# A change to a kernel

A Trainium2 kernel in Tile. Each change is traced through the code before it is run; then its result is given, and at the end why.

## The inputs

From the reference program:

~~~python
kernel_name = 'mk_adaln_ffn_d4_seqx_r4_0d8495'
~~~

The reference program's inputs, by name, type and shape:

~~~text
x: float32 [2, 1024, 256]
cond_1024: float32 [2, 256]
mask_SxS_bk0: bool [1024, 1024]
L0_cond_weight: float32 [256, 256]
L0_ffn_gate_w: float32 [256, 32]
L0_ffn_shared_gate_w: float32 [256, 512]
L0_ffn_shared_up_w: float32 [256, 512]
L0_ffn_shared_down_w: float32 [512, 256]
L0_ffn_routed_gate_w: float32 [32, 256, 512]
L0_ffn_routed_up_w: float32 [32, 256, 512]
L0_ffn_routed_down_w: float32 [32, 512, 256]
L1_cond_Wq: float32 [256, 256]
L1_cond_Wk: float32 [256, 256]
L1_cond_Wv: float32 [256, 256]
L1_cond_Wt: float32 [256, 256]
L1_cond_Wo: float32 [256, 256]
L1_ffn_sim_matrix: float32 [256, 16]
L1_ffn_gates: float32 [16]
L1_ffn_q_proj: float32 [16, 256, 128]
L1_ffn_k_proj: float32 [16, 256, 128]
L1_ffn_v_proj: float32 [16, 256, 128]
L1_ffn_o_proj: float32 [16, 128, 256]
L2_cond_W_router: float32 [8, 512]
L2_cond_router_bias: float32 [8]
L2_cond_s_w1: float32 [2, 512, 256]
L2_cond_s_w3: float32 [2, 512, 256]
L2_cond_s_w2: float32 [2, 256, 512]
L2_cond_r_w1: float32 [8, 256, 256]
L2_cond_r_w2: float32 [8, 256, 256]
L2_ffn_gate_W: float32 [8, 256]
L2_ffn_w1_e: float32 [8, 256, 1024]
L2_ffn_w3_e: float32 [8, 256, 1024]
L2_ffn_w2_e: float32 [8, 1024, 256]
L2_ffn_w1_s: float32 [8, 256, 128]
L2_ffn_w3_s: float32 [8, 256, 128]
L2_ffn_w2_s: float32 [8, 128, 256]
L3_cond_router_W: float32 [512, 8]
L3_cond_router_bias: float32 [8]
L3_cond_w1: float32 [256, 512]
L3_cond_w3: float32 [256, 512]
L3_cond_w2: float32 [512, 256]
L3_cond_W1e: float32 [8, 256, 256]
L3_cond_W2e: float32 [8, 256, 256]
L3_ffn_Wg: float32 [256, 16]
L3_ffn_W1: float32 [16, 256, 512]
L3_ffn_b1: float32 [16, 512]
L3_ffn_W2: float32 [16, 512, 256]
L3_ffn_b2: float32 [16, 256]
~~~

## The kernel

This version passes the check below. Parts that the changes do not touch are left out, as marked.

~~~python
from contextlib import ExitStack
from itertools import chain
import concourse.bass as bass
import concourse.tile as tile
from concourse import mybir
from concourse._compat import with_exitstack
from concourse.masks import make_identity
F32 = mybir.dt.float32
I32 = mybir.dt.int32
U32 = mybir.dt.uint32
U8 = mybir.dt.uint8
BF16 = mybir.dt.bfloat16
AF = mybir.ActivationFunctionType
ALU = mybir.AluOpType
AX = mybir.AxisListType
PSUM = bass.MemoryType.PSUM
DRAM = bass.MemoryType.DRAM
P = 128
D = 256
DR = D + 2
S = 1024
N = 2048
NT = N // P
# ... lines 24 to 29 stand in the diff
class Ctx:
    pass
class Ring:
    def __init__(self, t, n):
        self.t, self.n, self.i, self.held = t, n, 0, set()
    def take(self, m=1, hold=None):
        while self.i + m > self.n or self.held & set(range(self.i, self.i + m)):
            self.i = self.i + 1 if self.i + m < self.n else 0
        i, self.i = self.i, self.i + m
        if hold is not None:
            self.held |= set(range(i, i + m))
            hold += range(i, i + m)
        return self.t[:, i * 1024:(i + m) * 1024]
# ... lines 43 to 45 left out
class Sets:
    def __init__(self, t):
        self.t, self.c = t, {}
    def tile(self, shape, dtype, name, tag):
        i = self.c.get(tag, 0)
        self.c[tag] = i + 1
        j = 2 * ("ew1", "ew3", "ew2").index(tag) + i % 2
        ap = self.t[:, j * 2048:(j + 1) * 2048]
        if dtype != F32:
            ap = ap.bitcast(dtype)
        if len(shape) == 3:
            ap = ap.rearrange("p (a b) -> p a b", b=shape[2])
        return ap
# ... lines 59 to 65 stand in the diff
    make_identity(nc, k.ident)
    k.ones = cp.tile([P, P], F32, name="ones")
    nc.vector.memset(k.ones, 1.0)
    k.before = cp.tile([P, P], F32, name="before")
    nc.gpsimd.affine_select(out=k.before, in_=k.ones, compare_op=ALU.is_ge, fill=0.0,
                            base=-1, pattern=[[1, P]], channel_multiplier=-1)
# ... lines 72 to 76 left out
    nc.gpsimd.affine_select(out=k.hm, in_=k.ones[:, 0:8], compare_op=ALU.is_ge, fill=0.0,
                            base=0, pattern=[[-16, 8]], channel_multiplier=1)
    nc.gpsimd.affine_select(out=k.hm, in_=k.hm, compare_op=ALU.is_ge, fill=0.0,
                            base=15, pattern=[[16, 8]], channel_multiplier=-1)
    ii = k.zero.bitcast(I32)[:, 0:CAP]
    nc.gpsimd.iota(ii, pattern=[[1, CAP]], base=0, channel_multiplier=0)
    k.iota = cp.tile([P, CAP], F32, name="iota")
# ... lines 84 to 87 left out
    nc.gpsimd.iota(it, pattern=[[P, NT]], base=0, channel_multiplier=1)
    k.tok = cp.tile([P, NT], F32, name="tok")
# ... lines 90 to 108 left out
def _consts1(k, cp):
# ... lines 110 to 112 left out
    nc.gpsimd.affine_select(out=k.sel, in_=k.sel, compare_op=ALU.is_equal, fill=0.0,
                            base=0, pattern=[[-1, 16], [0, P]], channel_multiplier=1)
# ... lines 115 to 131 left out
    ixf = pool.tile([P, NT, 8], F32, name=name + "_ixf", tag="ixf")
# ... lines 133 to 138 left out
def _one_hot(k, pool, ixf, n, E, name, tag=None):
    oh = pool.tile([P, NT, E], F32, name=name, tag=tag or name)
# ... lines 141 to 150 left out
def _route(k, pool, psum, M, cum, E, T, nslots, nsets, name):
# ... lines 152 to 159 left out
    cs = pool.tile([P, E], F32, name=name + "_cs", tag="r_cs")
# ... lines 161 to 168 left out
    end = pool.tile([P, E], F32, name=name + "_end", tag="r_end")
    nc.vector.tensor_tensor_scan(end, k.ones[:, 0:E], nt, 0.0, ALU.mult, ALU.add)
    base = pool.tile([P, E], F32, name=name + "_base", tag="r_base")
    nc.vector.tensor_sub(base, end, nt)
    nc.vector.tensor_scalar_mul(base, base, float(T))
    pos = pool.tile([P, NT, E], F32, name=name + "_pos", tag="r_pos")
# ... lines 175 to 178 left out
    of = pool.tile([P, nslots], F32, name=name + "_of", tag="r_of")
# ... lines 180 to 187 left out
    eid = pool.tile([1, nslots], I32, name=name + "_eid", tag="r_eid")
    nc.vector.tensor_copy(eid, ef)
    used = pool.tile([1, 1], I32, name=name + "_used", tag="r_used")
    nc.vector.tensor_copy(used, end[0:1, E - 1:E])
    return pos, eid, of, used
def _rows_of(k, pool, oh, pos, E, name, tag=None):
    nc = k.nc
    t = pool.tile([P, NT, E], F32, name=name + "_w", tag="rt")
    nc.vector.tensor_mul(t, oh, pos)
    f = pool.tile([P, NT], F32, name=name + "_f", tag="r_f")
    nc.vector.tensor_reduce(f, t, AX.X, ALU.add)
# ... lines 199 to 204 stand in the diff
                                                              mybir.DependencyReason.DATA))
class Rows:
    def __init__(self, k, ap, zero):
        self.k, self.ap, self.n = k, ap, 0
        self.old, self.new, self.read = [], [], [i.ins.name for i in zero]
    def begin(self):
        self.n += 1
        self.old, self.new, self.read = self.read, [], []
    def scatter(self, rows, idx, ref=None, **end):
        k = self.k
        i = k.nc.gpsimd.indirect_dma_start(out=self.ap, out_offset=bass.IndirectOffsetOnAxis(ap=idx, axis=0),
                                           in_=rows, in_offset=None, **end)
        group = "%s%d" % (self.ap.tensor.name, self.n)
        k.tc.declare_no_dep(i.ins, group=group, reason="rows of their own")
# ... lines 219 to 223 left out
    def paced(self, rows, idxs):
        todo = [(rows[:, t, :], idx[:, t:t + 1]) for t in range(NT) for idx in idxs]
        return [lambda ref=None, a=a: self.scatter(*a, ref) for a in todo]
    def load(self, dst, src):
        i = self.k.nc.sync.dma_start(dst, src)
        _after(self.k, i, self.new)
        self.read.append(i.ins.name)
        return i
class Lead:
    def __init__(self, k, routing, at, per):
        self.k, self.at, self.per = k, at, per
        self.n, self.sends, self.made, self.late = 0, [], None, max(at)
        self.parts = routing(self)
        while 0 in self.at:
            self.part()
    def part(self):
        self.at = self.at[1:]
        next(self.parts, None)
# ... lines 242 to 247 stand in the diff
                    self.sends.pop(0)()
        elif self.n > self.late:
            for _ in range(min(self.per, len(self.sends))):
                self.sends.pop(0)(mul)
    def finish(self):
        while self.sends:
# ... lines 254 to 261 stand in the diff
    return k.nc.sync.dma_start(dst.rearrange("(p r) d -> p r d", p=P).rearrange("p (m r) d -> p m (r d)", r=n),
                               _bc(src.rearrange("p r d -> p (r d)"), 1, [P, m, n * d]))
def _token_major(k, psum, src, t, ref=None):
    ps = psum.tile([P, 2, P], F32, name="ps_tm", tag="t", bufs=2)
    for c in range(2):
        i = k.nc.tensor.transpose(ps[:, c, :], src[:, c, t * P:(t + 1) * P], k.ident)
        if ref is not None:
            _behind(k, i, ref)
    return ps.rearrange("p c d -> p (c d)")
def _channel_major(k, psum, rows, ref=None, made=None):
    ps = psum.tile([P, 2, P], F32, name="ps_cm", tag="t", bufs=2)
# ... lines 273 to 282 left out
        ps = psum.tile([E, 4, P], F32, name="ps_gt", tag="t", bufs=2)
# ... lines 284 to 287 left out
    ps = psum.tile([P, TB], F32, name="ps_sp", tag="sp", bufs=2)
    k.nc.tensor.matmul(ps, k.sel[0:E, e, :], GT[0:E, tb * TB:(tb + 1) * TB], start=True, stop=True)
    return ps
def _layer0(k):
    nc, A, XT, HT, Xt, Ht = k.nc, k.A, k.XT, k.HT, k.Xt, k.Ht
    E, F, T, NOV = 32, 512, P, 21
    C = 96
    NS = E * C // T
# ... lines 296 to 302 left out
    def weights(src):
        ws = [k.ring.take().rearrange("p (c f) -> p c f", f=f) for f in (F, F, D)]
        for w, n in zip(ws, ("L0_r1", "L0_r3", "L0_r2")):
            sent.append(nc.sync.dma_start(w, A[n][src].rearrange("o (c p) f -> p (o c) f", p=P)))
        return ws
    units = [k.R[:, i * 1024:(i + 1) * 1024] for i in (*range(5, 20), 0, 1)] + \
        [XT[:, c, h * 1024:(h + 1) * 1024] for c in range(2) for h in range(2)] + [HT[:, c, 0:1024] for c in range(2)]
    ws = [[None] * 3 for _ in range(E)]
    kinds = [("L0_r1", F), ("L0_r3", F), ("L0_r2", D)]
    todo = [(e, j) for e in range(E) for j in range(3)]
    def ahead(free, ref=None):
# ... lines 314 to 321 left out
        rp = ctx.enter_context(tc_pool(k, "l0r", 1))
        pool = ctx.enter_context(tc_pool(k, "l0p", 2))
        psum = ctx.enter_context(tc_pool(k, "l0ps", 4, PSUM))
        warm = psum.tile([P, 4, P], F32, name="warm0", tag="mm")
        for _ in range(4):
# ... lines 327 to 334 left out
        hold = []
# ... lines 336 to 367 left out
        def stream(t, mm=None):
# ... lines 369 to 396 left out
        got = []
        shared(0, lead)
        rows, eid, nov, end = got
# ... lines 400 to 402 left out
        slots = Slots(k, pool, psum, ref=sent[-1])
# ... lines 404 to 432 left out
    k.ring.i = 7
# ... lines 434 to 445 left out
        k.ring.held = set(held)
        slots = Slots(k, pool, psum)
# ... lines 448 to 459 left out
        k.ring.i, k.ring.held = free[0], set(free[1])
    def rest(clear=False):
# ... lines 462 to 505 left out
    oh = _one_hot(k, pool, ixf, 0, E, name + "_oh", "s_oh")
# ... lines 507 to 518 left out
    w = pool.tile([P, NT, E], F32, name=name + "_w", tag="rt")
# ... lines 520 to 522 left out
    cs = pool.tile([P, E], F32, name=name + "_cs", tag="s_cs")
# ... lines 524 to 530 left out
    end = pool.tile([P, E], F32, name=name + "_end", tag="s_end")
    nc.vector.tensor_tensor_scan(end, k.ones[:, 0:E], nt, 0.0, ALU.mult, ALU.add)
    base = pool.tile([P, E], F32, name=name + "_base", tag="s_base")
# ... lines 534 to 547 left out
    rows = keep.tile([P, NT], U32, name=name + "_rows", tag="s_rows")
# ... lines 549 to 589 left out
    nc, A = k.nc, k.A
# ... lines 591 to 599 left out
        mm = pool.tile([P, S], U8, name="l1_mm", bufs=2)
# ... lines 601 to 610 left out
    nc.tensor.matmul(pd, k.ones, d1, start=True, stop=True)
# ... lines 612 to 654 left out
        E = 16
# ... lines 656 to 696 left out
    nc, (_, row) = k.nc, _layer1_sums(k)
# ... lines 698 to 702 left out
    nc, XT, Xt = k.nc, k.XT, k.Xt
    E, w = 16, k.w1
# ... lines 705 to 710 left out
        last = i
# ... lines 712 to 714 left out
        for _ in range(n):
# ... lines 716 to 748 left out
            ps = psum.tile([P, TB], F32, name=name, tag="mm")
# ... lines 750 to 862 left out
        hi = _inv_sqrt(nc, pool, hn, [P, 2], "s_hi")
# ... lines 864 to 868 left out
        ixf = pool.tile([P, 2, 8], F32, name="s_ixf")
# ... lines 870 to 938 left out
        col, rows = _layer1_sums(k)
# ... lines 940 to 942 left out
        W1, W3, _ = k.l2
# ... lines 944 to 971 left out
    nc, A, XT, HT = k.nc, k.A, k.XT, k.HT
# ... lines 973 to 1099 left out
    nc, A, XT, HT = k.nc, k.A, k.XT, k.HT
    E = 16
# ... lines 1102 to 1231 left out
def _logits(k, psum, pool, src, w, E, name, dst, func=None, bias=None):
    nc = k.nc
    ps = psum.tile([P, TB], F32, name="ps_lt", tag="mm")
# ... lines 1235 to 1243 left out
        nc.scalar.activation(lt, ps, func, bias=bias)
# ... lines 1245 to 1248 left out
def _behind(k, inst, ref):
    k.tc.add_manual_dep(inst.ins, ref.ins.name,
                        mybir.DependencyInfo(mybir.DependencyClass.NoSync,
                                             mybir.DependencyReason.SCHED_ONLY))
def _warm(k, psum, ref, n, **tile):
    ps = psum.tile([P, TB], F32, name="warm", **(tile or {"tag": "mm"}))
    for _ in range(n):
# ... lines 1256 to 1258 left out
        ref = i
    return ref
def _shared(k, pool, psum, X, tb, W1, W3, W2, nf, hook=None, mid=None):
    nc = k.nc
    cols = slice(tb * TB, (tb + 1) * TB)
    po = [psum.tile([P, 2, D], F32, name="spo%d" % i, tag="o", bufs=2) for i in range(2)]
    mul = None
    def end(f, a, mul, ref):
        for g in range(4):
            mm = nc.tensor.matmul(po[g // 2][:, g % 2, :], a[:, g * P:(g + 1) * P], W2[:, f, :],
                                  start=f == 0 and g % 2 == 0, stop=f == nf - 1,
                                  skip_group_check=True)
            if ref is not None:
                _behind(k, mm, ref)
        if hook:
            hook(f, mul, mm)
# ... lines 1275 to 1278 left out
        for ps, W in ((pg, W1), (pu, W3)):
# ... lines 1280 to 1289 left out
        mul = nc.vector.tensor_mul(a, sg, pu)
# ... lines 1291 to 1295 left out
    cols = slice(0, TB)
    po = [psum.tile([P, 2, D], F32, name="spo%d" % i, tag="o", bufs=2) for i in range(2)]
    todo, last = [], []
# ... lines 1299 to 1301 left out
        for ps, W in ((pg, W1), (pu, W3)):
# ... lines 1303 to 1308 left out
        mul = nc.vector.scalar_tensor_tensor(g, u, bias[:, 2 + n // 4, 0:1], g, ALU.add, ALU.mult)
# ... lines 1310 to 1315 left out
    for n, (f, a, mul) in enumerate(todo):
# ... lines 1317 to 1323 left out
def _back(k, psum, src, dst, t, ref=None):
    ps = psum.tile([P, 2, P], F32, name="ps_bk", tag="t", bufs=2)
# ... lines 1326 to 1331 left out
class Combine:
    def __init__(self, k, pool, psum, rows, dst, dstT, per, lead, nf):
        self.k, self.pool, self.psum, self.rows = k, pool, psum, rows
        self.dst, self.dstT, self.per, self.lead, self.nf = dst, dstT, per, lead, nf
        self.added, self.put = 0, 0
    def add(self, t, ref=None):
# ... lines 1338 to 1343 left out
        self.added = t + 1
# ... lines 1345 to 1355 left out
    def finish(self):
        for t in range(self.added, NT):
            self.add(t)
        for t in range(self.put, NT):
            i = _back(self.k, self.psum, self.dst, self.dstT, t)
        return i
def _name_rows(k, rows, ixf, base):
    k.nc.vector.tensor_scalar_add(rows[:, :, D], k.tok2, float(base))
    k.nc.vector.tensor_copy(rows[:, :, D + 1], ixf[:, :, 0])
class Tokens:
    def __init__(self, k, pool, psum, gate, dst, dstT, nf, next=None):
        self.k, self.pool, self.psum, self.gate = k, pool, psum, gate
        self.dst, self.dstT, self.next = dst, dstT, next
# ... lines 1369 to 1380 stand in the diff
                i = k.nc.vector.tensor_scalar_mul(d, y[:, n, :], g)
            else:
                i = k.nc.vector.scalar_tensor_tensor(d, y[:, n, :], g, d, ALU.mult, ALU.add)
            if ref is not None:
                _behind(k, i, ref)
        self.added = t + 1
    def back(self, t, ref=None):
        _back(self.k, self.psum, self.dst, self.dstT, t, ref)
        self.put = t + 1
    def hook(self, f, mul, mm):
        h, self.h = self.h, self.h + 1
        mul = self.mul = mul or self.mul
# ... lines 1393 to 1399 left out
    def pair(self):
        for t in range(self.added, min(self.added + 2, NT)):
            self.add(t)
        for t in range(self.put, self.added):
            self.back(t)
    def finish(self):
        while self.put < NT:
            self.pair()
def _slot_weights(k, eid, i, sets, E):
    nc, ns = k.nc, len(sets)
    e = nc.sync.value_load(eid[0:1, i:i + 1], min_val=0, max_val=E)
    new = {} if i < ns else {"cond": e < E}
    e = nc.s_assert_within(e, 0, E - 1, skip_runtime_bounds_check_because="at E the load is skipped")
    for t, a in sets[i % ns]:
        nc.sync.dma_start(t, a[bass.ds(e, 1)].rearrange("o (c p) f -> p (o c) f", p=P), **new)
    return [t for t, _ in sets[i % ns]]
# ... lines 1416 to 1424 stand in the diff
                _behind(self.k, self.load, self.ref)
    def rows(self, i, made=None):
        k, nc, pool = self.k, self.k.nc, self.pool
        self.fetch(i)
# ... lines 1429 to 1435 stand in the diff
            self.dst[i] = pool.tile([P, 1], U32, name="sdst", bufs=5)
            j = nc.vector.scalar_tensor_tensor(self.dst[i], xs[:, D:D + 1], -float(self.base), n,
                                               ALU.add, ALU.add)
# ... lines 1439 to 1451 stand in the diff
        self.turn(lo)
    def stage(self, insts):
        for i in insts:
            if self.last is not None:
                _behind(self.k, i, self.last)
        self.last = insts[-1]
    def fetch(self, i):
        if i < self.hi:
            self.slots.fetch(i)
    def turn(self, i):
        if i < self.hi:
            made = []
# ... lines 1464 to 1470 stand in the diff
        self.close()
        part = next(p)
        while part is not None:
            self.stage(part)
            self.part = part
            part = next(p)
        self.old = i, p
    def close(self):
        if self.old:
            i, p = self.old
            self.stage(next(p))
            self.slots.put(i, next(p))
            self.old = None
# ... lines 1484 to 1503 left out
        a = pool.tile([P, 4 * nh, P], F32, name="fa")
# ... lines 1505 to 1523 left out
class Split:
    def __init__(self, k, pool, psum, slots, F, hi):
        self.k, self.pool, self.psum, self.slots, self.F, self.n = k, pool, psum, slots, F, F // P
        self.hi = hi
        self.xT, self.last, self.old = {}, None, None
# ... lines 1529 to 1532 left out
        self.last = insts[-1]
    def product(self, name, xT, cols, j):
        ps = self.psum.tile([P, self.F], F32, name=name, tag="mm")
# ... lines 1536 to 1539 left out
    def turn(self, a):
        n, nc = self.n, self.k.nc
        pt = self.psum.tile([P, n, P], F32, name="fpt", tag="mm")
        self.stage([nc.tensor.transpose(pt[:, f, :], a[:, f * P:(f + 1) * P], self.k.ident)
                    for f in range(n)])
        aT = self.pool.tile([P, n, P], F32, name="faT", tag="fa")
        nc.vector.tensor_copy(aT[:, 0:n // 2], pt[:, 0:n // 2])
        nc.scalar.copy(aT[:, n // 2:], pt[:, n // 2:])
        return aT
    def end(self, i, aT, cols):
        n, nc = self.n, self.k.nc
        po = self.psum.tile([P, D], F32, name="fpo", tag="o", bufs=2)
        self.stage([nc.tensor.matmul(po[r, :], aT[:, f, r], w[2][:, f, :], start=f == 0,
                                     stop=f == n - 1, skip_group_check=True)
                    for f in range(n) for r, w in cols])
        y = self.pool.tile([P, D], F32, name="ys", bufs=4)
        nc.scalar.copy(y, po)
        self.slots.put(i, y)
    def slot(self, i, cols):
# ... lines 1559 to 1568 left out
        a = pool.tile([P, self.F], F32, name="fa", tag="sa")
        mul = nc.vector.tensor_mul(a, sg, pu)
# ... lines 1571 to 1575 left out
    def rows(self, i):
        if i >= self.hi:
            return
        for n in range(i, min(i + 3 if i else 4, self.hi)):
            self.slots.fetch(n)
        made = []
        self.xT[i] = self.slots.rows(i, made)
        self.stage(made)
    def finish(self):
        self.end(*self.old)
def _cond_moe(k, name, wr, bias, W1, W3, W2, nf, hold, R1, R2, gate_mult, final, lead, most, next=None):
    nc, A, XT, HT, Xt, Ht = k.nc, k.A, k.XT, k.HT, k.Xt, k.Ht
    rp, pool, psum = k.rp, k.pool, k.psum
# ... lines 1589 to 1597 stand in the diff
        _logits(k, psum, rp, XT, w, E, name, s, AF.Sigmoid, k.small[wr, "b"])
# ... lines 1599 to 1614 stand in the diff
        big = rp.tile([P, NT], F32, name=name + "_big", tag="big")
        nc.vector.tensor_single_scalar(big, den, 1e-9, ALU.is_gt)
        nc.vector.tensor_scalar_add(den, den, 1e-9)
        nc.vector.reciprocal(den, den)
        nc.vector.tensor_mul(den, den, big)
        nc.vector.tensor_scalar(big, big, -0.5, 0.5, ALU.mult, ALU.add)
        gate = []
        for n in range(2):
            nc.vector.tensor_mul(oh[n], oh[n], s)
            g = rp.tile([P, NT], F32, name=name + "_g%d" % n, tag="g%d" % n)
            nc.vector.tensor_reduce(g, oh[n], AX.X, ALU.add)
            nc.vector.tensor_mul(g, g, den)
            nc.vector.tensor_add(g, g, big)
# ... lines 1628 to 1633 stand in the diff
        else:
            po = _shared(k, pool, psum, XT, tb, W1, W3, W2, nf, hook, mid)
        for i in range(2):
            t = tb * 4 + i * 2
            if added():
                nc.vector.scalar_tensor_tensor(Ht[:, t:t + 2, :], po[i], final, Ht[:, t:t + 2, :],
# ... lines 1640 to 1646 stand in the diff
        lead_.hook(f, mul, mm)
    for tb in range(lead):
# ... lines 1649 to 1657 stand in the diff
    used = nc.values_load(used[0:1, 0:1], min_val=0, max_val=NS)
    slots(0, most)
# ... lines 1660 to 1667 stand in the diff
    c.there = NT
    k.ring.drop(hold)
    if next:
        next.finish(c)
    else:
        c.finish()
def _shared_pieces(k, F, hold):
    m = F // 512
    W1, W3 = (k.ring.take(m, hold).rearrange("p (c f) -> p c f", f=F) for _ in range(2))
    return W1, W3, k.ring.take(m, hold).rearrange("p (c f) -> p c f", f=D)
def _shared_loads(k, ws, *names):
    for w, n in zip(ws, names):
        _wload(k.nc, w, k.A[n])
def _shared_weights(k, n1, n3, n2, F, hold):
    ws = _shared_pieces(k, F, hold)
# ... lines 1683 to 1686 left out
def _layer2_ffn(k):
    nc, A, XT, HT, Xt, Ht = k.nc, k.A, k.XT, k.HT, k.Xt, k.Ht
    rp, pool, psum = k.rp, k.pool, k.psum
    E, F, T, NS, base = 8, 1024, P, 39, 4096
    hold = []
    shw = _shared_weights(k, "L2_w1s", "L2_w3s", "L2_w2s", F, hold)
    gw = k.small["L2_gw"]
    sets = []
# ... lines 1695 to 1698 left out
    def routing(lead):
        lg = rp.tile([P, NT, E], F32, name="l2f_lg", tag="lg")
        _logits(k, psum, rp, HT, gw, E, "l2f", lg)
        m8, ixf = _top(nc, rp, lg, E, "l2f")
        _name_rows(k, k.Hr, ixf, base)
        oh = [_one_hot(k, rp, ixf, n, E, "l2f_oh%d" % n, "oh%d" % n) for n in range(2)]
        M = rp.tile([P, NT, E], F32, name="l2f_M", tag="M")
# ... lines 1706 to 1708 left out
        pos, eid, of, used = _route(k, rp, psum, M, cum, E, T, NS, len(sets), "l2f")
        rows = [_rows_of(k, rp, oh[n], pos, E, "l2f_rows%d" % n, "rows%d" % n) for n in range(2)]
        k.x.begin()
        lead.sends = k.x.paced(k.Hr, rows)
# ... lines 1713 to 1718 left out
        gate = []
# ... lines 1720 to 1725 left out
        lead.made = gate, eid, of, used
# ... lines 1727 to 1732 left out
    lead = Lead(k, routing, (2, 4), 2)
    for tb in range(3):
        shared(tb, lead.hook)
    gate, eid, of, used = lead.finish()
    k.t.begin()
    by = Slots(k, pool, psum, of, base)
    def slots(lo, hi):
        series = Series(k, by, lo, hi)
# ... lines 1741 to 1754 left out
    k.ring.drop(hold)
    k.l3_hold = []
    k.l3 = _shared_weights(k, "L3_s1", "L3_s3", "L3_s2", 512, k.l3_hold)
    c.finish()
class Last:
    E, F = 16, 512
    K, PARTS = P, 32
    def __init__(self, k):
        self.k, E = k, self.E
# ... lines 1764 to 1772 stand in the diff
        self.val = rp.tile([P, NT], F32, name="l3f_val")
        self.z = rp.tile([P, 4, 2, self.K], BF16, name="l3f_z")
        self.cum = rp.tile([P, NT + 1, E], F32, name="l3f_cum")
        self.acc = rp.tile([P, NT, 7], F32, name="l3f_acc")
        self.ids = rp.tile([P, NT, 2, E], BF16, name="l3f_ids")
# ... lines 1778 to 1790 stand in the diff
        nc.vector.memset(self.acc, 0.0)
        for t in range(NT):
            c = sum((q + 1) * TB - max(t * P, q * TB) for q in range(t // 4, NB) if self.on_act(t))
            c -= P * sum(self.on_act(u) for u in range(4 * (t // 4) + 4) if u <= t)
            nc.gpsimd.memset(self.acc[:, t, 4:5], float(c))
        nc.vector.memset(self.z, 0.0)
        for side, at, v in ((0, self.E, 1.0), (1, self.E, -1.0)):
            nc.vector.memset(self.z[:, :, side, at:at + 1], v)
        for i in range(3):
            nc.vector.memset(self.z[:, :, 0, self.PARTS + 2 * i:self.PARTS + 2 * i + 1], 1.0)
            nc.vector.memset(self.z[:, :, 1, self.PARTS + 2 * i + 1:self.PARTS + 2 * i + 2], -1.0)
        nc.vector.memset(self.cum[:, 0, :], 0.0)
        nc.vector.tensor_scalar(self.down, k.iota[:, 0:self.E], -1.0, float(self.E), ALU.mult, ALU.add)
        nc.vector.tensor_scalar_add(self.th, k.iota[:, 0:NT], 1.0)
        nc.sync.dma_start(k.hx[:, D:2 * D].rearrange("(t p) d -> p t d", p=P), k.Xt)
        self.weights()
    def on_act(self, t):
        return t % 2 == 1
    def sides(self, q):
# ... lines 1810 to 1817 stand in the diff
        ts, cols = slice(4 * q, 4 * q + 4), slice(q * TB, (q + 1) * TB)
        got = {}
        def behind(i, ref):
# ... lines 1821 to 1827 stand in the diff
                    i = nc.tensor.matmul(ps[32 * j:32 * j + 32, :], k.small["L3_Wg"][:, c, :],
                                         k.HT[:, c, (4 * q + j) * P:(4 * q + j + 1) * P],
                                         start=c == 0, stop=c == 1, skip_group_check=True)
                    behind(i, mm)
            lt = got["lt"] = pool.tile([P, P], F32, name="l3f_lt")
            nc.scalar.copy(lt, ps)
        def top(mul, mm):
            pl = psum.tile([P, 4, 32], F32, name="l3f_pl", tag="mm")
            i = nc.tensor.transpose(pl.rearrange("p j r -> p (j r)"), got["lt"], k.ident)
            behind(i, mm)
# ... lines 1838 to 1851 left out
        def rows(mul, mm):
            oh, z, v, n = self.oh[:, ts, :], self.z, self.val[:, ts], self.PARTS
# ... lines 1854 to 1882 left out
        def beats(t):
            def unit(mul, mm):
                lo = max(t * P, q * TB)
                own = t >= 4 * q
                n = (q + 1) * TB - lo
                d = psum.tile([P, TB], F32, name="l3f_d", tag="mm")
                left, right = self.sides(t // 4)[0], self.sides(q)[1]
                i = nc.tensor.matmul(d[:, 0:n], left[:, (t % 4) * P:(t % 4 + 1) * P], right[:, TB - n:TB],
                                     start=True, stop=not own, skip_group_check=True)
                behind(i, mm)
# ... lines 1893 to 1899 stand in the diff
                                         accum_out=to)
                else:
                    i = nc.vector.scalar_tensor_tensor(w[:, 0:n], d[:, 0:n], 0.0,
# ... lines 1903 to 1939 stand in the diff
        nc.vector.tensor_reduce(rank, self.acc, AX.X, ALU.add)
        rank16 = k.rp.tile([P, NT], BF16, name="l3f_rank16")
        nc.vector.tensor_scalar_mul(rank16, rank, 0.5)
        ps = k.psum.tile([P, 2, 2, E], F32, name="l3f_pi", tag="t", bufs=2)
        for h in range(2):
            A = k.pool.tile([P, 8, CAP], BF16, name="l3f_A", tag="fa")
            nc.vector.tensor_tensor(A, _bc(k.iota16, 1, [P, 8, CAP]),
                                    _bc(rank16[:, 8 * h:8 * h + 8], 2, [P, 8, CAP]), ALU.is_equal)
# ... lines 1948 to 1953 left out
        self.src, self.dst, _ = self.numbers(ps[:, 0], E, "")
# ... lines 1955 to 1960 left out
        self.ref = _warm(k, k.psum, ref, 10)
        s, d, made = self.numbers(pg, 4, "g")
        self.src, self.dst = ([t[:, i:i + 1] for t, n in ((a, E), (b, 4)) for i in range(n)]
                              for a, b in ((self.src, s), (self.dst, d)))
# ... lines 1965 to 1974 left out
    def numbers(self, ps, n, name):
# ... lines 1976 to 1980 left out
        src = k.rp.tile([P, n], U32, name="l3f_src" + name)
# ... lines 1982 to 1984 left out
        dst = k.rp.tile([P, n], U32, name="l3f_dst" + name)
        return src, dst, nc.vector.tensor_copy(dst, t[2])
    def run(self):
        k, nc, E, F = self.k, self.k.nc, self.E, self.F
        pool, psum, b1 = k.pool, k.psum, k.small["L3_b1"]
        X = k.HT.rearrange("p c n -> p (c n)").rearrange("p (b f) -> p b f", f=2 * D)
# ... lines 1991 to 1993 left out
        def fetch(n):
            if n < len(order):
                i = order[n]
                at[i] = X[:, (n + 4) % 8, :]
                _gather(k, at[i], k.hx, self.src[i])
        def end(i, po, b2):
            y = pool.tile([P, D], F32, name="ys", bufs=4)
            nc.vector.tensor_tensor(y, po, b2, ALU.add)
            nc.vector.tensor_tensor(y, y, at[i][:, D:2 * D], ALU.add)
            s = nc.gpsimd.indirect_dma_start(
                out=k.out, out_offset=bass.IndirectOffsetOnAxis(ap=self.dst[i], axis=0),
                in_=y, in_offset=None, bounds_check=N - 1, oob_is_err=False)
            k.tc.declare_no_dep(s.ins, group="out", reason="rows of their own")
            k.tc.add_to_no_dep_group("out", s.ins)
            _after(k, s, self.outs)
# ... lines 2009 to 2023 left out
        def group(i, xT):
            ws = self.w[4 * i:4 * i + 4]
# ... lines 2026 to 2050 left out
        for n, i in enumerate(order):
            xT = pool.tile([P, 2, P], F32, name="xsT", bufs=3)
            nc.vector.tensor_copy(xT, _channel_major(k, psum, at[i], self.ref))
            if i < E:
                end(i, slot(i, xT), self.b2[:, i, :])
            else:
                end(i, group(i - E, xT), self.b2g[:, i - E, :])
                for e in range(4 * (i - E), 4 * (i - E) + 4):
                    k.ring.drop(self.w[e][2])
                self.weights()
# ... lines 2061 to 2067 stand in the diff
        return k.tc.tile_pool(name=name, bufs=bufs)
    return k.tc.tile_pool(name=name, bufs=bufs, space=space)
@with_exitstack
def kernel_body(ctx: ExitStack, tc: tile.TileContext, A, out):
    k = Ctx()
    k.tc, k.nc, k.A, k.out = tc, tc.nc, A, out
    nc = k.nc
    k.cp = ctx.enter_context(tc.tile_pool(name="const", bufs=1))
    mp = ctx.enter_context(tc.tile_pool(name="main", bufs=1))
    k.XT = mp.tile([P, 2, N], F32, name="XT")
    k.HT = mp.tile([P, 2, N], F32, name="HT")
    k.acc = mp.tile([P, NT * DR], F32, name="ACC")
    k.ACC = k.acc[:, 0:2 * N].rearrange("p (c s) -> p c s", s=N)
    k.Xr = mp.tile([P, NT, DR], F32, name="Xt")
    k.Xt = k.Xr[:, :, 0:D]
    k.R = mp.tile([P, 20 * 1024], F32, name="ring")
    k.ring = Ring(k.R, 20)
    k.sets = Sets(k.R)
    k.Hr = k.acc.rearrange("p (t d) -> p t d", d=DR)
    k.Ht = k.Hr[:, :, 0:D]
    k.zero = k.Hr[:, NT - 1, :]
    k.zeros = k.Hr[:, NT - 4:, :]
    _consts(k)
    dp = ctx.enter_context(tc.tile_pool(name="rows", bufs=1, space=DRAM))
# ... lines 2092 to 2097 stand in the diff
        _layer0(k)
    k.rp = ctx.enter_context(tc.tile_pool(name="route", bufs=1))
    k.psum = ctx.enter_context(tc.tile_pool(name="ps", bufs=4, space=PSUM))
    with tc.tile_pool(name="work", bufs=2) as k.pool:
# ... lines 2102 to 2158 left out
def kernel(**inputs):
# ... lines 2160 to 2165 left out
    arrays, A = {}, {}
    for name, a in _arrays({n: _np.asarray(v) for n, v in inputs.items()}).items():
        a = _np.ascontiguousarray(a)
        arrays[f"in_{name}"] = a
        A[name] = nc.dram_tensor(f"in_{name}", a.shape, _mybir.dt.from_np(a.dtype), kind="ExternalInput").ap()
# ... lines 2171 to 2175 left out
~~~

## The check

Each version is built for the chip and then run in the instruction-level simulator with its race detector on. The run must end, and the outputs must be finite and agree with the reference within bounds. A version can fail by a data race, a semaphore race, a deadlock, NaN or inf, wrong values, a read of memory that it has not written, or a refusal by the build. The simulator fills memory that was never written with NaN and refuses most reads of bytes that still belong to an earlier tile. Tile gives a tile its slot at its first write; tiles of one tag take their slots in the order in which the code first writes them, while other ready work may be reordered; a deadlock over slots is found when the kernel is built.

## Change 1, to the kernel above

~~~diff
--- before.py
+++ after.py
@@ -24,6 +24,7 @@
 TB = 512
 NB = N // TB
 CAP = 160
+FAR = 12
 NONE = 65536.0
 BIG = 3.4028234663852886e38
 OFF = 3.3895313892515355e38
@@ -59,7 +60,7 @@
 def _bc(ap, axis, shape):
     return ap.unsqueeze(axis).to_broadcast(shape)
 def _wload(nc, t, src):
-    nc.sync.dma_start(t, src.rearrange("(c p) f -> p c f", p=P))
+    return nc.sync.dma_start(t, src.rearrange("(c p) f -> p c f", p=P))
 def _consts(k):
     nc, cp = k.nc, k.cp
     k.ident = cp.tile([P, P], F32, name="ident")
@@ -199,6 +200,59 @@
     u = pool.tile([P, NT], U32, name=name, tag=tag or name)
     nc.vector.tensor_copy(u, f)
     return u
+def _split_rows(k, pool, oh, pos, E, name):
+    nc = k.nc
+    f = pool.tile([P, 2, NT], F32, name=name + "_pf")
+    for n in range(2):
+        t = pool.tile([P, NT, E], F32, name=name + "_w%d" % n, tag="rt")
+        nc.vector.tensor_mul(t, oh[n], pos)
+        nc.vector.tensor_reduce(f[:, n, :], t, AX.X, ALU.add)
+    u = pool.tile([P, 2, NT], U32, name=name + "_pu")
+    nc.vector.tensor_copy(u, f)
+    r = pool.tile([P, 2, NT], U32, name=name + "_pr")
+    nc.vector.tensor_single_scalar(r, u, P - 1, ALU.bitwise_and)
+    nc.vector.tensor_single_scalar(u, u, 7, ALU.logical_shift_right)
+    r16 = pool.tile([P, 2 * NT], BF16, name=name + "_r16")
+    s16 = pool.tile([P, 2 * NT], BF16, name=name + "_s16")
+    nc.vector.tensor_copy(r16, r.rearrange("p n t -> p (n t)"))
+    nc.vector.tensor_copy(s16, u.rearrange("p n t -> p (n t)"))
+    return r16, s16
+def _by_place(k, pool, r16, s16, nslots, room, name):
+    nc = k.nc
+    room = room.bitcast(BF16)
+    A = room[:, 0:2 * NT * P].rearrange("p (i r) -> p i r", r=P)
+    B = room[:, 2 * NT * P:2 * NT * (P + 2 * nslots)].rearrange("p (i c s) -> p i c s", c=2, s=nslots)
+    for i in range(0, 2 * NT, NT // 2):
+        w = slice(i, i + NT // 2)
+        nc.vector.tensor_tensor(A[:, w], _bc(k.iota16[:, 0:P], 1, [P, NT // 2, P]),
+                                _bc(r16[:, w], 2, [P, NT // 2, P]), ALU.is_equal)
+    for n in range(2):
+        w = slice(n * NT, n * NT + NT)
+        nc.vector.tensor_tensor(B[:, w, 1], _bc(k.iota16[:, 0:nslots], 1, [P, NT, nslots]),
+                                _bc(s16[:, w], 2, [P, NT, nslots]), ALU.is_equal)
+        nc.vector.tensor_tensor(B[:, w, 0], B[:, w, 1], _bc(k.th16, 2, [P, NT, nslots]), ALU.mult)
+        nc.vector.tensor_scalar_mul(B[:, w, 1], B[:, w, 1], k.lo[:, n:n + 1])
+    return A, B
+def _tokens_of(k, pool, psum, A, B, nslots, ref, name):
+    nc = k.nc
+    ps = psum.tile([P, 2, nslots], F32, name=name + "_pi", tag="mm")
+    for i in range(2 * NT):
+        mm = nc.tensor.matmul(ps.rearrange("p c s -> p (c s)"), A[:, i], B[:, i].rearrange("p c s -> p (c s)"),
+                              start=i == 0, stop=i == 2 * NT - 1)
+        _behind(k, mm, ref)
+        ref = mm
+    lo, n, a, z = (pool.tile([P, nslots], F32, name=name + "_n%d" % i) for i in range(4))
+    src, dst = (pool.tile([P, nslots], U32, name=name + x) for x in ("_src", "_dst"))
+    nc.vector.tensor_copy(lo, ps[:, 1, :])
+    nc.vector.tensor_scalar(z, ps[:, 0, :], 0.0, NONE, ALU.is_equal, ALU.mult)
+    nc.vector.scalar_tensor_tensor(a, ps[:, 0, :], float(P), lo, ALU.mult, ALU.add)
+    nc.vector.tensor_single_scalar(n, lo, float(P), ALU.is_ge)
+    nc.vector.scalar_tensor_tensor(a, n, -float(P), a, ALU.mult, ALU.add)
+    nc.vector.tensor_scalar(a, a, -float(P), 0.0, ALU.add, ALU.max)
+    nc.vector.tensor_copy(src, a)
+    nc.vector.scalar_tensor_tensor(n, a, 2.0, n, ALU.mult, ALU.add)
+    nc.vector.tensor_tensor(dst, n, z, ALU.add)
+    return src, dst
 def _after(k, inst, names):
     for n in names:
         k.tc.add_manual_dep(inst.ins, n, mybir.DependencyInfo(mybir.DependencyClass.Sync,
@@ -242,6 +296,7 @@
     def hook(self, f, mul, mm):
         self.n += 1
         if self.n in self.at:
+            self.mm = mm
             self.part()
             if not self.at:
                 for _ in range(min(self.per, len(self.sends))):
@@ -254,8 +309,8 @@
             self.sends.pop(0)()
         return self.made
 def _gather(k, rows, src, idx):
-    k.nc.gpsimd.indirect_dma_start(out=rows, out_offset=None, in_=src,
-                                   in_offset=bass.IndirectOffsetOnAxis(ap=idx, axis=0))
+    return k.nc.gpsimd.indirect_dma_start(out=rows, out_offset=None, in_=src,
+                                          in_offset=bass.IndirectOffsetOnAxis(ap=idx, axis=0))
 def _zero_rows(k, dst, src):
     n, d = src.shape[1], dst.shape[1]
     m = dst.shape[0] // P // n
@@ -1369,12 +1424,12 @@
         self.h = self.added = self.put = self.there = 0
         self.done = None
         self.mul = None
-        self.by = [0, 0, 1, 3, 4, 6, 7, 9, 10, 12, 13, 15, 16, 16, 16, 16] if nf == 8 else \
-                  [0, 0, 2, 4, 6, 8, 10, 12]
+        self.by = [0, 0, 1, 3, 4, 6, 7, 9, 10, 12, 13, 15, 16, 16, 16, 16] if not next else \
+                  [0, 0, 2, 4, 6, 8, 10, 12, 14, 16, 16, 16, 16, 16, 16, 16]
     def add(self, t, ref=None):
         k, d = self.k, self.dst[:, t, :]
         y = self.pool.tile([P, 2, D], F32, name="yt", bufs=5)
-        k.t.load(y, k.tbuf[2 * t * P:2 * (t + 1) * P, :].rearrange("(p n) d -> p n d", n=2))
+        self.load = k.t.load(y, k.tbuf[2 * t * P:2 * (t + 1) * P, :].rearrange("(p n) d -> p n d", n=2))
         for n in range(2):
             g = self.gate[n][:, t:t + 1]
             if n == 0 and t >= self.there:
@@ -1416,9 +1471,15 @@
 class Slots:
     def __init__(self, k, pool, psum, of=None, base=0, ref=None):
         self.k, self.pool, self.psum, self.of, self.base, self.ref = k, pool, psum, of, base, ref
-        self.xs, self.dst = {}, {}
-    def fetch(self, i):
-        if i not in self.xs:
+        self.xs, self.dst, self.table = {}, {}, None
+    def fetch(self, i, ref=None):
+        if i not in self.xs and self.table:
+            rows, src, _ = self.table
+            self.xs[i] = rows[:, i % rows.shape[1], :]
+            g = _gather(self.k, self.xs[i], self.k.xrow, src[:, i:i + 1])
+            if ref is not None:
+                _after(self.k, g, [ref.ins.name])
+        elif i not in self.xs:
             self.xs[i] = self.pool.tile([P, DR], F32, name="xs", bufs=4)
             self.load = self.k.x.load(self.xs[i], self.k.xbuf[i * P:(i + 1) * P, :])
             if self.ref is not None:
@@ -1429,7 +1490,9 @@
         xs = self.xs.pop(i)
         xT = pool.tile([P, 2, P], F32, name="xsT", bufs=3)
         turned = nc.vector.tensor_copy(xT, _channel_major(k, self.psum, xs, made=made))
-        if self.of is not None:
+        if self.table:
+            self.dst[i] = self.table[2][:, i:i + 1]
+        elif self.of is not None:
             n = pool.tile([P, 1], F32, name="sn", bufs=3)
             j = nc.vector.tensor_tensor(n, xs[:, D + 1:D + 2], self.of[:, i:i + 1], ALU.not_equal)
             _behind(k, j, turned)
@@ -1439,13 +1502,13 @@
             _behind(k, j, turned)
         return xT
     def put(self, i, y):
-        if self.of is None:
+        if self.of is None and not self.table:
             self.k.nc.scalar.dma_start(self.k.ybuf[i * P:(i + 1) * P, :], y)
         else:
             self.k.t.scatter(y, self.dst.pop(i), bounds_check=2 * N - 1, oob_is_err=False)
 class Series:
-    def __init__(self, k, slots, lo, hi):
-        self.k, self.slots, self.hi = k, slots, hi
+    def __init__(self, k, slots, lo, hi, far=2):
+        self.k, self.slots, self.hi, self.far = k, slots, hi, far
         self.xT, self.last, self.old = {}, None, None
         self.fetch(lo)
         self.fetch(lo + 1)
@@ -1464,7 +1527,7 @@
             self.xT[i] = self.slots.rows(i, made)
             self.stage(made)
     def slot(self, i, products, weights):
-        self.fetch(i + 2)
+        self.fetch(i + self.far)
         p = products(self.xT.pop(i), *weights())
         self.turn(i + 1)
         self.stage(next(p))
@@ -1589,9 +1652,10 @@
     E, T, NS = 8, P, 39
     base = 0 if next else 8192
     w, rb = k.small[wr], k.small[bias]
-    sets = []
+    sets, room = [], []
     for i in range(4):
-        r = k.ring.take(1, hold).rearrange("p (n c f) -> p n c f", n=2, f=D)
+        room.append(k.ring.take(1, hold))
+        r = room[-1].rearrange("p (n c f) -> p n c f", n=2, f=D)
         sets.append([(r[:, 0], A[R1]), (r[:, 1], A[R2])])
     def routing(lead_):
         s = rp.tile([P, NT, E], F32, name=name + "_s", tag="s")
@@ -1599,16 +1663,21 @@
         sel = rp.tile([P, NT, E], F32, name=name + "_sel", tag="lg")
         nc.vector.tensor_tensor(sel, s, _bc(rb, 1, [P, NT, E]), ALU.add)
         _, ixf = _top(nc, rp, sel, E, name)
-        _name_rows(k, k.Xr, ixf, base)
+        if not next:
+            _name_rows(k, k.Xr, ixf, base)
         oh = [_one_hot(k, rp, ixf, n, E, name + "_oh%d" % n, "oh%d" % n) for n in range(2)]
         M = rp.tile([P, NT, E], F32, name=name + "_M", tag="M")
         nc.vector.tensor_add(M, oh[0], oh[1])
         cum = _running(k, rp, M, E, name)
         yield
         pos, eid, of, used = _route(k, rp, psum, M, cum, E, T, NS, len(sets), name)
-        rows = [_rows_of(k, rp, oh[n], pos, E, name + "_rows%d" % n, "rows%d" % n) for n in range(2)]
-        k.x.begin()
-        lead_.sends = k.x.paced(k.Xr, rows)
+        if next:
+            AB = _by_place(k, rp, *_split_rows(k, rp, oh, pos, E, name), NS,
+                           HT.rearrange("p c n -> p (c n)"), name)
+        else:
+            rows = [_rows_of(k, rp, oh[n], pos, E, name + "_rows%d" % n, "rows%d" % n) for n in range(2)]
+            k.x.begin()
+            lead_.sends = k.x.paced(k.Xr, rows)
         nc.vector.tensor_mul(M, M, s)
         den = rp.tile([P, NT], F32, name=name + "_den", tag="den")
         nc.vector.tensor_reduce(den, M, AX.X, ALU.add)
@@ -1628,6 +1697,11 @@
             nc.vector.tensor_scalar_mul(g, g, gate_mult * final)
             gate.append(g)
         lead_.made = gate, eid, of, used
+        if next:
+            yield
+            src, dst = _tokens_of(k, rp, psum, *AB, NS, lead_.mm, name)
+            by.table = HT.rearrange("p c n -> p (c n)").rearrange("p (b f) -> p b f", f=D), src, dst
+            lead_.sends = [lambda ref=None, i=i: by.fetch(i, ref) for i in range(FAR)]
     def shared(tb, hook=None, mid=None, added=lambda: False):
         if nf == 8 and tb == 0:
             po = _shared_first(k, pool, psum, XT, W1, W3, W2, hook)
@@ -1640,7 +1714,8 @@
                                                ALU.mult, ALU.add)
             else:
                 nc.scalar.activation(Ht[:, t:t + 2, :], po[i], AF.Copy, scale=final)
-    lead_ = Lead(k, routing, *((1, 7), 2) if nf == 8 else ((1, 3), 4))
+    by = Slots(k, pool, psum, None, base)
+    lead_ = Lead(k, routing, *((1, 7), 2) if nf == 8 else ((1, 3, 5), 3))
     def hook(f, mul, mm):
         if k.late and lead_.n >= 6:
             k.late.pop(0)(mul)
@@ -1649,9 +1724,10 @@
         shared(tb, hook)
     gate, eid, of, used = lead_.finish()
     k.t.begin()
-    by = Slots(k, pool, psum, of, base)
+    if not next:
+        by.of = of
     def slots(lo, hi):
-        series = Series(k, by, lo, hi)
+        series = Series(k, by, lo, hi, FAR if next else 2)
         for i in range(lo, hi):
             series.slot(i, _gelu_products(k, pool, psum), lambda: _slot_weights(k, eid, i, sets, E))
         series.close()
@@ -1660,8 +1736,9 @@
     with k.tc.If(used > most):
         slots(most, NS)
     if next:
+        next.room = [w for r in room for w in (r.bitcast(BF16)[:, i * TB:(i + 1) * TB] for i in range(4))]
         next.begin()
-    c = Tokens(k, pool, psum, gate, Ht, HT, nf, next)
+    c = Tokens(k, pool, psum, gate, Ht, HT, nf * (NB - lead), next)
     for tb in range(lead, NB):
         c.there = tb * 4
         shared(tb, c.hook, c.hook, lambda: c.added >= tb * 4 + 4)
@@ -1764,9 +1841,19 @@
         rp = k.rp
         self.w = []
         self.parts = [self.chunk(q) for q in range(NB)]
-        self.plan = {5: [0], 6: [0], 7: [0, 1]}
+        self.plan = {5: [0], 6: [0], 7: [0, 1], 8: [1, 0, 0], 9: [1, 2, 0, 0], 10: [2, 1, 1], 11: [2, 1, 1],
+                     12: [1, 1, 1, 1], 13: [2] * 4, 14: [2] * 4, 15: [2] * 4}
+        self.pend, self.beat = [], 0
         k.iota16 = rp.tile([P, CAP], BF16, name="iota16")
         k.nc.vector.tensor_copy(k.iota16, k.iota)
+        k.th16 = rp.tile([P, NT], BF16, name="th16")
+        k.nc.vector.tensor_scalar_add(k.th16, k.iota[:, 0:NT], 1.0)
+        k.lo = rp.tile([P, 2], F32, name="lo")
+        k.nc.vector.tensor_copy(k.lo[:, 0:1], k.tok[:, 0:1])
+        k.nc.vector.tensor_scalar_add(k.lo[:, 1:2], k.tok[:, 0:1], float(P))
+        for q in range(NB):
+            k.nc.sync.dma_start(k.xrow[q * TB:(q + 1) * TB, :].rearrange("(t p) d -> p t d", p=P),
+                                k.Xt[:, 4 * q:4 * q + 4, :])
         k.one16 = rp.tile([P, P], BF16, name="one16")
         k.nc.vector.memset(k.one16, 1.0)
         self.oh = rp.tile([P, NT, E], F32, name="l3f_oh")
@@ -1778,13 +1865,15 @@
         self.down = rp.tile([P, E], F32, name="l3f_down")
         self.th = rp.tile([P, NT], F32, name="l3f_th")
         self.outs = []
-    def weights(self):
+    def weights(self, ref=None):
         k = self.k
         while len(self.w) < self.E and k.ring.n - len(k.ring.held) >= 2:
             hold = []
             W1, W2 = (k.ring.take(1, hold).rearrange("p (c f) -> p c f", f=f) for f in (self.F, D))
             for w, n in ((W1, "L3_W1"), (W2, "L3_W2")):
-                _wload(k.nc, w, k.A[n][len(self.w)])
+                i = _wload(k.nc, w, k.A[n][len(self.w)])
+                if ref is not None:
+                    _behind(k, i, ref)
             self.w.append((W1, W2, hold))
     def begin(self):
         k, nc = self.k, self.k.nc
@@ -1810,8 +1899,14 @@
         x = self.k.HT[0:self.K, 0, q * TB:(q + 1) * TB].bitcast(BF16)
         return x[:, 0:TB], x[:, TB:2 * TB]
     def at(self, h, mul, mm):
+        self.end(mul, mm)
         for q in self.plan.get(h, ()):
             self.parts[q].pop(0)(mul, mm)
+    def end(self, mul, mm):
+        pend, self.pend, i = self.pend, [], None
+        for p in pend:
+            i = p(mul, mm) or i
+        return i
     def chunk(self, q):
         k, nc, E = self.k, self.k.nc, self.E
         pool, psum = k.pool, k.psum
@@ -1821,7 +1916,7 @@
             if ref is not None:
                 _behind(k, i, ref)
         def logits(mul, mm):
-            nc.sync.dma_start(k.hx[cols, 0:D].rearrange("(t p) d -> p t d", p=P), k.Ht[:, ts, :])
+            nc.scalar.dma_start(k.hx[cols, 0:D].rearrange("(t p) d -> p t d", p=P), k.Ht[:, ts, :])
             ps = psum.tile([P, P], F32, name="l3f_pt", tag="mm")
             for c in range(2):
                 for j in range(4):
@@ -1893,7 +1988,11 @@
                 if own:
                     nc.tensor.matmul(d[:, 0:P], k.ident16, k.not16, start=False, stop=True,
                                      skip_group_check=True)
-                w = pool.tile([P, TB], BF16, name="l3f_b", tag="xs", bufs=4)
+                if q < NB - 1:
+                    w = self.room[self.beat % len(self.room)]
+                    self.beat += 1
+                else:
+                    w = pool.tile([P, TB], BF16, name="l3f_b", tag="xs", bufs=4)
                 to = self.acc[:, t, q:q + 1]
                 if self.on_act(t):
                     nc.scalar.activation(w[:, 0:n], d[:, 0:n], AF.Sign, bias=k.minus, scale=2.0 ** 30,
@@ -1903,37 +2002,48 @@
                                                        k.two.to_broadcast([P, n]), ALU.is_gt, ALU.mult,
                                                        accum_out=to)
                     behind(i, mul)
-                if t == 0:
-                    got["cs"] = psum.tile([P, TB], F32, name="l3f_cs", tag="o", bufs=2)
-                nc.tensor.matmul(got["cs"][:, TB - n:TB], k.one16, w[:, 0:n], start=t == 0,
-                                 stop=t == 4 * q + 3, skip_group_check=True)
-                if t == 4 * q + 3:
-                    less = pool.tile([1, TB], F32, name="l3f_less", tag="fa")
-                    nc.scalar.activation(less, got["cs"][0:1, :], AF.Copy, scale=-1.0)
+                ws = got.setdefault("ws", [])
+                ws.append((t, n, w))
+                def total(mul, mm):
+                    for t, n, w in ws:
+                        if t == 0:
+                            got["cs"] = psum.tile([P, TB], F32, name="l3f_cs",
+                                                  **(dict(tag="mm") if q < NB - 1 else dict(tag="o", bufs=2)))
+                        i = nc.tensor.matmul(got["cs"][:, TB - n:TB], k.one16, w[:, 0:n], start=t == 0,
+                                             stop=t == 4 * q + 3, skip_group_check=True)
+                        behind(i, mm)
+                    ws.clear()
+                    if t == 4 * q + 3:
+                        got["less"] = pool.tile([1, TB], F32, name="l3f_less", tag="fa")
+                        nc.scalar.activation(got["less"], got["cs"][0:1, :], AF.Copy, scale=-1.0)
+                        self.pend.append(turn)
+                def turn(mul, mm):
                     ps = psum.tile([P, 4], F32, name="l3f_pc", tag="t", bufs=2)
                     for j in range(4):
-                        i = nc.tensor.matmul(ps[:, j:j + 1], less[:, j * P:(j + 1) * P], k.ones[0:1, 0:1],
-                                         start=True, stop=True, skip_group_check=True)
+                        i = nc.tensor.matmul(ps[:, j:j + 1], got["less"][:, j * P:(j + 1) * P],
+                                             k.ones[0:1, 0:1], start=True, stop=True, skip_group_check=True)
+                        behind(i, mm)
                     nc.vector.tensor_copy(self.acc[:, ts, 6], ps)
                     return i
+                if q == NB - 1 or t == 4 * q + 3:
+                    self.pend.append(total)
             return unit
         return [logits, top, rows] + [beats(t) for t in range(4 * q + 4)]
     def finish(self, c):
         k, nc, E = self.k, self.k.nc, self.E
         self.b2 = k.XT.rearrange("p c n -> p (c n)").rearrange("p (e f) -> p e f", f=D)
         for e in range(E):
-            nc.sync.dma_start(self.b2[:, e, :], k.A["L3_b2"][e:e + 1].to_broadcast([P, D]))
-        self.weights()
-        p0, p1, p2, p3 = self.parts
-        todo = [c.pair, c.pair, p1[0:1], p2[0:1], p3[0:1], p0, p2[1:2], p1[1:2], p3[1:2], p1[2:], p2[2:3],
-                p3[2:3], p2[3:], p3[3:]]
-        ref = None
-        for x in todo:
-            if callable(x):
-                x()
-            else:
-                for p in x:
-                    ref = p(None, None) or ref
+            i = nc.sync.dma_start(self.b2[:, e, :], k.A["L3_b2"][e:e + 1].to_broadcast([P, D]))
+            _behind(k, i, c.load)
+        self.weights(c.load)
+        assert c.added == NT
+        c.pair()
+        ref = self.end(None, None)
+        for p in self.parts:
+            while p:
+                p.pop(0)(None, None)
+                ref = self.end(None, None) or ref
+        ref = self.end(None, None) or ref
         ref = _warm(k, k.psum, ref, 6)
         assert c.put == NT
         rank = k.rp.tile([P, NT], F32, name="l3f_rank")
@@ -2061,7 +2171,7 @@
             fetch(n + 5)
 def _layer3(k):
     last = Last(k)
-    _cond_moe(k, "l3c", "L3_wr", "L3_rb", *k.l3, k.l3_hold, "L3_r1", "L3_r2", 1.0, 1.0 / 3.0, 3, 37, last)
+    _cond_moe(k, "l3c", "L3_wr", "L3_rb", *k.l3, k.l3_hold, "L3_r1", "L3_r2", 1.0, 1.0 / 3.0, 2, 37, last)
     last.run()
 def tc_pool(k, name, bufs, space=None):
     if space is None:
@@ -2092,6 +2202,7 @@
     k.xbuf = dp.tile([47 * P, DR], F32, name="xbuf")
     k.tbuf = dp.tile([2 * N, D], F32, name="tbuf")
     k.ybuf = dp.tile([47 * P, D], F32, name="ybuf")
+    k.xrow = dp.tile([N, D], F32, name="xrow")
     k.hx = dp.tile([N, 2 * D], F32, name="hx")
     with ExitStack() as l1:
         k.pre = l1.enter_context(tc_pool(k, "l1pre", 1))
~~~

### Trace

1. Hunks in order.
 - `FAR = 12`; `_wload` and `_gather` now return their instruction.
 - `_split_rows`, `_by_place`, `_tokens_of`: tiles in `rp`, bf16 one-hots in HT, and one PSUM tile of tag "mm".
 - `Lead.hook` stores `mm`. `Tokens.by` has 16 entries when `next` is set, and `self.load` is kept.
 - `Slots.fetch/rows/put` get a `table` path that gathers from `xrow` into HT blocks. `Series` gets `far`.
 - `_cond_moe`: `room` keeps the four set pieces of the ring, a third `yield` is added, `by` is created early, and `next.room` is set.
 - `Last`: new plan, `pend`, `th16`, `lo`, and the `xrow` load. `weights(ref)`, `at`/`end`, and the beats write into `room`. `finish` is reordered.
 - `_layer3` passes lead 2. `xrow` is a DRAM tile of [N, D].

2. Does the routing reach its third part? Layer 3 has F=512, so nf=4, and two leading blocks give 8 hooks. Parts run at n=1, 3 and 5. The third sets 12 sends; n=5, 6, 7 and 8 send 3 each, which makes 12. `lead_.mm` is set before `self.part()`, and `by` is bound before `Lead(...)`. This holds.

3. Do A and B fit HT? Viewed as bf16, HT is 8192 wide. A takes 2*16*128 = 4096, and B runs to 32*(128+78) = 6592. It fits. The gathers into blocks 0..11 overwrite A and B after the matmuls that read them in program order, and Tile tracks that WAR on HT.

4. Are the token numbers right? B's first half is t+1 (at most 16) and its second is p + 128n (at most 255); both are exact in bf16. One match per slot row gives a = 128(t+1) + p + 128n. Taking off 128n and 128 leaves 128t+p, and dst is 2a+n. An empty row has ps0=0, so z=65536 pushes dst past `bounds_check=2 * N - 1`, while `ALU.max` with 0 makes src=0. The PSUM tile is 78 fp32, within one bank. Each VectorE instruction names `ps` once, so the one-PSUM-input rule is kept.

5. Who writes `xrow`? `Last.__init__` loads it in four DMAs of 512 rows from `k.Xt`, before `_cond_moe`. The gathers come later and read a tracked DRAM tile. Closed.

6. HT block reuse: slot i fetches i+12 into block (i+12)%16, last used by slot i-4, whose transposes precede it in the code. At the end, hi=37 stops fetches at 36, and the If series fetches 37 and 38. No index reaches 39.

7. Does `by` suit the 16 hooks of tb 2 and 3? At tb=2 `there`=8, and h=7 targets 12. Rows 8..11 are then fresh products, and `c.added >= 12` makes `shared` accumulate. At tb=3, h=9 reaches 16 and `added()` is true. How far the hook calls `back` stands in left-out lines.

8. Does the plan empty the first three chunks? Chunk sizes are 3+4q+4: 7, 11, 15 and 19. Zeros in the plan: 1+1+1+2+2 = 7. Ones: 1+1+1+2+2+4 = 11. Twos: 1+1+1+4+4+4 = 15. So `beats` of q=0..2 are all emitted by h=15, and only chunk 3 remains for `finish`.

9. When are the `room` buffers of q=2 read? For q<3 each beat writes `w = self.room[self.beat % len(self.room)]` and appends to `ws`. `total` is queued only under `if q == NB - 1 or t == 4 * q + 3`.
 - q=0 uses beats 0..3, q=1 uses 4..11, and q=2 uses 12..23.
 - Modulo 16 entries, q=2 sits in 12..15 and 0..7, which are set pieces 3, 0 and 1.
 - Reuse of 0..7 is safe if q=0 and q=1 were totalled. q=0 ends at h=9 and is totalled at h=10. q=1 ends at h=12 and is totalled when `at(13)` calls `self.end` first. That order is good.
 - q=2's last beat (t=11) is the last part of h=15. `at` calls `end` only at its start, so `total` of q=2, with all 12 `ws`, is still in `pend` when the hooks finish.

10. What happens between then and the read? `_cond_moe` runs `k.ring.drop(hold)` and then `next.finish(c)`. `hold` covers the three shared pieces and the four set pieces, 7 in all. In `finish` the order is the b2 loads, then `self.weights(c.load)`, then `c.pair()`, then `ref = self.end(None, None)`. The pending matmuls that read `w` from `room` are therefore written after the weight loads.

11. Do those loads take the `room` pieces? `weights` loops while `k.ring.n - len(k.ring.held) >= 2`.
 - If nothing else is held, `begin` found 13 pieces free and took 6 experts (12 pieces), leaving 1. After the drop 8 are free, so 4 more experts take all 8, including every set piece. `len(self.w)` goes 6 to 10, below 16.
 - Were one other piece held, at least 7 would still be free and 6 taken, so at least three of the four set pieces go.
 - The body of `drop` is left out; its use by name frees the held pieces.
 The overwrite is thus ordered by Tile: each weight DMA waits for the beat that wrote the bytes (WAW), and `total`'s matmul waits for the DMA (RAW). No race, but the matmul reads fp32 weights as bf16. `_behind(k, i, ref)` with `c.load` only places the DMA in the schedule and does not move it past `total`.

12. What follows from that read? Low halves of fp32 weights seen as bf16 carry effectively arbitrary exponents, so huge values, and NaN or inf at about one element in 256 unless the low bits are zero. `k.one16` sums each column over 128 partitions, so `cs` is ruined for many of chunk 2's columns and the columns before it that it covers. `less` carries it to `acc[:, ts, 6]`, then `rank`, then `rank16`. A NaN or out-of-range rank matches nothing in `k.iota16`, so that token enters no slot and its row of `out` is never scattered. Were the values merely finite, rows would still go missing or collide.

13. Remaining places. `less` (tag "fa") lives until `turn`. `cs` in tag "mm" is allocated and consumed within `total` and the copy. For q=3 each beat's `total` runs by the following `self.end`. The hx store on nc.scalar is a plain HWDGE DMA. No slot cycle shows there.

14. Weighing: the finding of steps 9 to 11 is met on every schedule, being program order. The build and race detector would not object, since the accesses are ordered. The forecast is a failing run with NaN or inf in the rank sums; finite wrong values are the second possibility, if the weights' low halves were harmless.

Verdict before the run: it produces NaN or inf (chance of passing: 6 in 100).

### Result

The version produced NaN or inf.

~~~text
NonfiniteError: ring_65 has 135 nan elements, 0.20599365234375%
~~~

## Trying a fix

Steps 9 to 12 found it. `ring_65` fits a `room` read: 135 NaN at 0.20599 percent means 65536 elements, a 128 by 512 bf16 `w`. The rate, about one in 485, fits fp32 weight bytes. `total` must be written before `weights` reuses the pieces.

~~~diff
--- before.py
+++ after.py
@@ -2036,8 +2036,8 @@
             i = nc.sync.dma_start(self.b2[:, e, :], k.A["L3_b2"][e:e + 1].to_broadcast([P, D]))
             _behind(k, i, c.load)
+        ref = self.end(None, None)
         self.weights(c.load)
         assert c.added == NT
         c.pair()
-        ref = self.end(None, None)
         for p in self.parts:
             while p:
~~~

`total` of chunk 2 now precedes the loads in program order, so each weight DMA waits for the matmuls reading its bytes. `turn` still follows the first part of chunk 3, and it reads only `less`, not `room`. The PSUM and pool tile counts do not change; only the "mm" and "fa" tiles come before the pair's "t" tiles. A fault hidden further on, in chunk 3 or `run`, is the main risk. Chance of passing: 88 in 100.

The patched version passed the check.

The pass confirms that the fault lay in writing the weight loads before chunk 2's `total`; the patched version was not run on a chip. The patch cures the fault and keeps the whole change; it also writes `total` before `c.pair()`. One wording in the forecast is false: `turn` "reads only `less`", but its matmul also takes `k.ones[0:1, 0:1]`, which lies outside `room` as well. No other place to mend shows in the printed lines.

## Why change 1 failed

The rule comes from the code: a read sees the last write before it in program order, and Tile orders accesses without restoring overwritten data. Before the change, `w` was a pool tile outside the ring, read by a matmul in the same beat, so neither the drop nor the loads could reach it. A chip running the failing order would also sum weight bytes, so it is harmed (not run).

The trace in hindsight. Steps 9 to 11 decided it and hold on recount: beats 12 to 23 in entries 12 to 15 and 0 to 7, 13 - 12 + 7 = 8 free pieces, four more experts. Step 9 rested on the left-out lines that call `at`, and step 11 on the unseen body of `drop`; the pass of the patched version agrees with both. The 8 free pieces are step 11's case in which nothing else is held.

Step 1, "a third `yield` is added": the routing had one `yield`, so the added one is the second; it opens the third part that step 2 counts.

Step 12's rate of about one element in 256 holds for the low halves it speaks of; over the whole operand it is about one in 512, near the reported 135 in 65536. Step 12, "the columns before it that it covers": `right[:, TB - n:TB]` with n at most 512 keeps `cs` to chunk 2's own columns.

Step 14 placed the failure in the rank sums; the message reports the ring bytes, and the rank sums were not reached. The failing run settles whether the weights' low halves were harmless: they were not. The patched version showed no second fault.

To carry over. When a change defers the read of a scratch buffer in shared memory, such as a ring, run the deferred list to its end and check that the last pending read is written before any code that overwrites its bytes, such as loads into released ring pieces. Ordering by Tile makes such an overwrite race-free but not correct.
